# A change to a kernel

A Trainium2 kernel in raw Bass. Each change is traced through the code before it is run; then its result is given, and at the end why.

## The inputs

From the reference program:

~~~python
kernel_name = 'mk_metaformer_d1_conv_nchw256_r2_0886f8'
~~~

The reference program's inputs, by name, type and shape:

~~~text
x: float32 [16, 128, 32, 32]
L0_conv_w_qkv: float32 [768, 128]
L0_conv_w_out: float32 [128, 256]
L0_conv_b_out: float32 [128]
L0_ffn_Wr: float32 [128, 8]
L0_ffn_br: float32 [8]
L0_ffn_W1: float32 [8, 128, 128]
L0_ffn_b1: float32 [8, 128]
L0_ffn_g1: float32 [8, 128]
L0_ffn_be1: float32 [8, 128]
L0_ffn_m1: float32 [8, 128]
L0_ffn_v1: float32 [8, 128]
L0_ffn_W2: float32 [8, 128, 128]
L0_ffn_b2: float32 [8, 128]
L0_ffn_g2: float32 [8, 128]
L0_ffn_be2: float32 [8, 128]
L0_ffn_m2: float32 [8, 128]
L0_ffn_v2: float32 [8, 128]
L0_ffn_Wo: float32 [8, 128, 128]
L0_ffn_bo: float32 [8, 128]
~~~

## The kernel

This version passes the check below. Parts that the changes do not touch are left out, as marked.

~~~python
from contextlib import ExitStack
import numpy as np
import concourse.bass as bass
from concourse import mybir
F32 = mybir.dt.float32
F32R = mybir.dt.float32r
ALU = mybir.AluOpType
ACT = mybir.ActivationFunctionType
AX = mybir.AxisListType
IMAGES, C, SIDE = 16, 128, 32
PIXELS = SIDE * SIDE
CHUNKS = PIXELS // 128
HEADS, HEAD_DIM = 8, 32
LATENT = HEADS * HEAD_DIM
EXPERTS, HIDDEN = 8, 128
BANK = 512
LN_C_EPS, LN_T_EPS, BN_EPS = 1e-6, 1e-5, 1e-3
G1, V1, B1, M1, BE1, G2, V2, B2, M2, BE2 = range(10)
# ... lines 19 to 25 stand in the diff
def at(t, n):
    return isinstance(t, int) and t == n
def metaformer_kernel(nc, x, w_qkv, w_out, b_out, Wr, br, W1, W2, Wo, small, bo, ident_in, heads_in, out):
    SLOTS = IMAGES * EXPERTS
    L3_LAG = 4
    RING = 4
    SPREAD = 2
# ... lines 33 to 39 stand in the diff
            return ctx.enter_context(nc.sbuf_tensor(name, shape, dt))
        def sem(name):
            return ctx.enter_context(nc.semaphore(name))
        psum = ctx.enter_context(nc.psum_tensor("psum", [128, 8, BANK], F32))
        def banks(first, n):
            return psum[:, first:first + n, :].rearrange("p b n -> p (b n)")
        w_hi = sb("w_hi", [128, 3, EXPERTS, 128], F32R)
        w_lo = sb("w_lo", [128, 3, EXPERTS, 128], F32R)
        ident = sb("ident", [128, 128])
# ... lines 49 to 51 left out
        bo_sb = sb("bo_sb", [EXPERTS, C])
        bo_full = sb("bo_full", [EXPERTS, C])
        wr_sb = sb("wr_sb", [C, EXPERTS])
        br_sb = sb("br_sb", [128, EXPERTS])
        feat = sb("feat", [128, CHUNKS, C])
        route_all = sb("route_all", [128, EXPERTS, PIXELS])
# ... lines 58 to 74 left out
        x1T = sb("x1T", [128, CHUNKS, C])
        ln_wait = sb("ln_wait", [128, CHUNKS])
        const = sb("const", [128, len(CONSTANTS), CHUNKS])
        x_in = [route_all[:, p] for p in (6, 7)]
        x_res = [sb(f"x_res{p}", [C, PIXELS]) for p in range(2)]
        xnT = [as_tokens(n) for n in (4, 5)]
        sb("spacer", [128, 48])
        xn_hi = [sb(f"xn_hi{p}", [C, PIXELS], F32R) for p in range(2)]
        xn_lo = [sb(f"xn_lo{p}", [C, PIXELS], F32R) for p in range(2)]
# ... lines 84 to 89 left out
        gT = sb("gT", [C, LATENT])
        ctxT = sb("ctxT", [128, 2, 128])
        y_sb = sb("y_sb", [128, 2, C])
# ... lines 93 to 99 stand in the diff
        k_out = [p_k, p_tok]
        p_late = banks(6, 2)
        ident_loaded, small_loaded = sem("ident_loaded"), sem("small_loaded")
        attn_w = sem("attn_w")
        expert_w = sem("expert_w")
# ... lines 105 to 119 stand in the diff
        rsum_done, y_moved, stats1_done, m_lo_done = sem("rsum_done"), sem("y_moved"), sem("stats1_done"), sem("m_lo_done")
        x1_done, xn_lo_done, stats2_done, norm2_first = sem("x1_done"), sem("xn_lo_done"), sem("stats2_done"), sem("norm2_first")
# ... lines 122 to 127 left out
        ln_done = [sem(f"ln_done{k}") for k in range(2)]
        norm1_done, norm2_last, feat_done = sem("norm1_done"), sem("norm2_last"), sem("feat_done")
# ... lines 130 to 155 left out
        xs_in = [sb(f"xs_in{p}", [C, PIXELS]) for p in range(2)]
        xs_hi = [sb(f"xs_hi{p}", [C, PIXELS], F32R) for p in range(2)]
# ... lines 158 to 167 left out
        xs_loaded = [sem(f"xs_loaded{p}") for p in range(2)]
# ... lines 169 to 172 left out
        turned, feat_moved, logits_done, step_done = sem("turned"), sem("feat_moved"), sem("logits_done"), sem("step_done")
# ... lines 174 to 176 left out
        l1_done, l2_done, l3_done = sem("l1_done"), sem("l2_done"), sem("l3_done")
# ... lines 178 to 181 left out
        xs_hi_done, xs_lo_done, x1_biased, out_done = sem("xs_hi_done"), sem("xs_lo_done"), sem("x1_biased"), sem("out_done")
        def slots(engine, slot, begin=BRIDGED):
            period = 2 * EXPERTS
# ... lines 185 to 191 stand in the diff
            for s in range(first + trips * period, SLOTS + L3_LAG):
                slot(s, s % period, s // EXPERTS)
        def exists(s):
            return not isinstance(s, int) or 0 <= s < SLOTS
        block = ctx.enter_context(nc.Block())
        @block.sync
        def _(sp):
            sp.dma_start(x_in[0], x[0]).then_inc(in_loaded[0], 16)
            sp.dma_start(small_sb[:], small).then_inc(small_loaded, 16)
            sp.dma_start(ident[:], ident_in).then_inc(ident_loaded, 16)
# ... lines 202 to 206 left out
            sp.dma_start(bo_sb[:], bo).then_inc(expert_w, 16)
            sp.dma_start(wr_sb[:], Wr).then_inc(expert_w, 16)
# ... lines 209 to 214 stand in the diff
                    sp.wait_ge(tx_done, t + 2)
# ... lines 216 to 238 stand in the diff
            sp.wait_ge(routeT_moved, 1)
            sp.dma_start(route_dram, routeT[:]).then_inc(route_stored, 16)
            sp.wait_ge(route_stored, 16)
            for e in range(SPREAD, EXPERTS):
# ... lines 243 to 255 stand in the diff
                sp.dma_start(x_res[p][:], x1_dram[b]).then_inc(x1_loaded[p], 16)
            with sp.Fori(0, IMAGES // 2 - 1) as i:
# ... lines 258 to 269 left out
        def _(pe):
            pe.wait_ge(ident_loaded, 16)
            def step(t, p, s, a, b, c, f, d):
# ... lines 273 to 276 left out
                if at(t, 0):
                    shift_weights()
                if c:
                    pe.wait_ge(g_moved, t)
                    for j in range(2):
                        half = slice(128 * j, 128 * (j + 1))
                        mm = pe.matmul(p_g[:, 256 + 128 * j:256 + 128 * (j + 1)], wvT[:, half], gT[:, half], start=True, stop=True)
                    mm.then_inc(ctx_done, 1)
                if f:
                    pe.wait_ge(x1_done, t - 1)
                    turn(p_chan, lambda n: x_res[p][:, 128 * n:128 * (n + 1)]).then_inc(x1t_done, 1)
                if b:
                    turn_e(t, 0, 0)
                if c:
                    pe.wait_ge(ctx_moved, t)
# ... lines 292 to 299 stand in the diff
                        wait(pe, copy1_done, t + 2)
# ... lines 301 to 306 stand in the diff
                if at(t, -2):
                    pe.wait_ge(attn_w, 4 * 16)
                    for k in range(4):
                        pe.transpose(p_chan[:, 128 * k:128 * (k + 1)], wqkv_sb[:, 2 + k, :], ident[:])
                    for j in range(2):
                        mm = pe.transpose(p_chan[:, BANK + 128 * j:BANK + 128 * (j + 1)],
                                          wout_sb[:, 128 * j:128 * (j + 1)], ident[:])
                    mm.then_inc(wT_done, 1)
                if at(t, 0):
                    turn_e(t, 0, 1)
                if at(t, -1):
# ... lines 318 to 320 left out
                    spread_scales(p_chan, S1)
                if a:
                    pe.wait_ge(norm1_done, t + 2)
                    if at(t, -1):
                        pe.wait_ge(norm1_first, 1)
                    if b:
# ... lines 327 to 336 stand in the diff
                    shifts_through_wo()
                if c:
                    pe.wait_ge(m_lo_done, t)
                    if f:
                        pe.wait_ge(copy2_done, t - 1)
                    else:
                        pe.wait_ge(w1_shifted, 1)
                    add_m(q)
# ... lines 345 to 353 stand in the diff
                    add_g(t, p, 1, 1)
            def add_m(q):
                for n in range(2):
                    px = slice(BANK * n, BANK * (n + 1))
                    pe.matmul(p_chan[:, px], mT_hi[:], xn_hi[q][:, px], start=True, stop=False)
# ... lines 359 to 369 stand in the diff
                mm.then_inc(bcast_done, 1)
            def shift_weights():
                pe.wait_ge(scaled, 2)
                for e in range(EXPERTS):
                    pe.matmul(p_chan[:, 128 * e:128 * (e + 1)], minus_mean[:], w_raw[:, 0, e, :], start=True, stop=False)
                    mm = pe.matmul(p_chan[:, 128 * e:128 * (e + 1)], cols[:, T1, e:e + 1].to_broadcast([128, 128]), ident[:],
                                   start=False, stop=True)
                mm.then_inc(shift_done, 1)
            def shifts_through_wo():
                pe.wait_ge(t2_ready, 1)
                for e in range(EXPERTS):
                    mm = pe.matmul(p_g[0:EXPERTS, 256:384], t2_diag[:].rearrange("p e f -> p (e f)")[:, 8 * e:8 * (e + 1)],
                                   w_raw[:, 2, e, :], start=e == 0, stop=e == EXPERTS - 1)
                mm.then_inc(wo_t2_done, 1)
            def turn(dst, chunk):
                return turn_part(dst, 128, chunk)
            def turn_part(dst, rows, chunk):
                for n in range(CHUNKS):
                    mm = pe.transpose(dst[0:rows, 128 * n:128 * (n + 1)], chunk(n), ident[:])
                return mm
            def k_half(t, p, j):
# ... lines 391 to 400 stand in the diff
                        mm = pe.matmul(k_out[j][:, px], w[:, half], xs[p][:, px],
                                       start=w is wkT_hi and xs is xn_hi, stop=xs is xn_lo)
                    mm.then_inc(k_done, 1)
            def turn_e(t, j, h):
                if h == 0:
                    pe.wait_ge(exp_done, 2 * t + j + 1)
                wait(pe, e_moved, 4 * t + 2 * j + h)
                for n in range(4):
                    chunk = 4 * h + n
                    mm = pe.transpose(p_e[:, 128 * n:128 * (n + 1)], ek[j][:, 128 * chunk:128 * (chunk + 1)], ident[:])
                mm.then_inc(e_done, 1)
            def add_g(t, p, j, h):
                pe.wait_ge(e_moved, 4 * t + 2 * j + h + 1)
                if isinstance(t, int) and t == j == h == 0:
                    pe.wait_ge(bo_full_done, 1)
                for n in range(4):
                    chunk = 4 * h + n
                    mm = pe.matmul(p_g[:, 128 * j:128 * (j + 1)], xnT[p][:, chunk, :], ekT[j][:, chunk, :],
# ... lines 419 to 428 left out
            def half_layer1(dst, s, n):
                px = slice(BANK * n, BANK * (n + 1))
                for w, part in ((w_hi, xs_hi[0]), (w_lo, xs_hi[0]), (w_hi, xs_lo[0])):
                    mm = pe.matmul(dst[:, px], w[:, 0, s, :], part[:, px], start=w is w_hi and part is xs_hi[0],
                                   stop=part is xs_lo[0], skip_group_check=True)
                return mm
            def layer1_into(dst, s):
                layer(dst, 0, s, xs_hi[0], xs_lo[0], True, True).then_inc(l1_done, 1)
            def layer1(s, k, image):
                e, p = k % EXPERTS, k // EXPERTS
                if e == 0:
                    pe.wait_ge(xs_lo_done, image + 1)
                wait(pe, h1_lo_done, s - 1)
                layer(z1[k % 2], 0, e, xs_hi[p], xs_lo[p], True, True).then_inc(l1_done, 1)
            def layer2(s, k):
                pe.wait_ge(h1_lo_done, s + 1)
                if isinstance(s, int) and s <= EARLY:
                    wait(pe, z2_moved, s)
# ... lines 447 to 449 left out
            def layer3(s, k, image):
# ... lines 451 to 456 left out
                if isinstance(s, int) and s == SLOTS - 1 + L3_LAG:
# ... lines 458 to 467 left out
            turn(p_tok, lambda n: x_res[0][:, 128 * n:128 * (n + 1)]).then_inc(x1t_done, 1)
            pe.wait_ge(g_moved, IMAGES)
            for j in range(2):
                half = slice(128 * j, 128 * (j + 1))
# ... lines 472 to 507 stand in the diff
            pe.wait_ge(feat_moved, 1)
# ... lines 509 to 516 stand in the diff
            pe.wait_ge(h1_lo_done, 5)
            turn(p_k, lambda n: route[:, n, 1:2].to_broadcast([128, 128])).then_inc(spread, 1)
            pe.wait_ge(routeT_moved, 1)
            for n in range(2):
# ... lines 521 to 524 left out
            layer1_into(p_late, 5)
# ... lines 526 to 531 left out
            def slot(s, k, image):
                if exists(s):
                    layer1(s, k, image)
                if exists(s - 1):
# ... lines 536 to 540 left out
        def _(act):
            def expert_weights_high(k):
                nc.scalar.copy(w_hi[:, k].rearrange("p e h -> p (e h)"),
                               w_raw[:, k].rearrange("p e h -> p (e h)")).then_inc(w_hi_done, 1)
            def step(t, p, s, a, b, c, f, d):
                q = 1 - p
                if c:
                    act.wait_ge(g_done, t)
                    wait(act, ctx_done, t - 1)
                    nc.scalar.copy(gT[:], p_g[:, 0:LATENT]).then_inc(g_moved, 1)
# ... lines 551 to 554 left out
                if f:
                    act.wait_ge(x1t_done, t - 1)
                    wait(act, norm2_first, t - 2)
                    wait(act, norm2_last, t - 2)
# ... lines 559 to 570 stand in the diff
                    if at(t, -1):
                        act.wait_ge(norm1_first, 1)
                    nc.scalar.copy(xT[:], p_k).then_inc(copy1_done, 1)
                if at(t, -2):
                    act.wait_ge(wT_done, 1)
                    nc.scalar.copy(wkT_hi[:], p_chan[:, 0:LATENT]).then_inc(wk_hi_done, 1)
                if a:
# ... lines 578 to 597 stand in the diff
                                                   bias=ln[1][:, SHIFT, n:n + 1], scale=ln[1][:, RSTD, n:n + 1])
                    ins.then_inc(norm2_first, 1)
                if at(t, 0):
                    act.wait_ge(scaled, 2)
                    expert_weights_high(2)
                if at(t, 1):
# ... lines 604 to 614 stand in the diff
                nc.scalar.copy(ekT[j][:, 4 * h:4 * h + 4, :].rearrange("p n d -> p (n d)"), p_e).then_inc(e_moved, 1)
            def exp_half(t, p, j):
                act.wait_ge(negmax_done, 2 * t + j + 1)
                wait(act, e_done, 4 * t + 2 * j - 2)
                if j == 0:
                    wait(act, rsum_done, t - 1)
                nc.scalar.activation(ek[j], k_out[j], ACT.Exp, bias=negmax[:, j:j + 1],
                                     accum_out=sums[p][:, j:j + 1]).then_inc(exp_done, 1)
            def h1_high(s, k, src=None):
                r = k % 2
                act.wait_ge(l1_done, s + 1)
                wait(act, l2_done, s - 1)
                nc.scalar.activation(h1_hi[r][:], z1[r] if src is None else src, ACT.Relu).then_inc(h1_hi_done, 1)
            def z2_out(s):
                act.wait_ge(l2_done, s + 1)
                nc.scalar.copy(z2_early[s], z2).then_inc(z2_moved, 1)
            def h2_high(s, k):
                r = k % RING
                act.wait_ge(h2w_done, s + 1)
                wait(act, l3_done, s - RING + 1)
                nc.scalar.copy(h2_hi[r][:], h2w[r]).then_inc(h2_hi_done, 1)
# ... lines 636 to 638 left out
            nc.scalar.copy(gT[:], p_g[:, 0:LATENT]).then_inc(g_moved, 1)
            act.wait_ge(x1t_done, IMAGES - 1)
# ... lines 641 to 648 stand in the diff
            z2_out(0)
            act.wait_ge(x1t_done, IMAGES)
# ... lines 651 to 667 stand in the diff
            act.wait_ge(spread, 1)
            nc.scalar.copy(route_all[:, 0, :], p_late).then_inc(spread_moved[0], 1)
            act.wait_ge(spread, 2)
            nc.scalar.copy(route_all[:, 1, :], p_k).then_inc(spread_moved[1], 1)
            h2_high(0, 0)
            act.wait_ge(bias_done, 1)
            nc.scalar.copy(bias_out, y).then_inc(bias_moved, 1)
            h2_high(1, 1)
            h1_high(5, 5)
            h2_high(2, 2)
            h2_high(3, 3)
            def slot(s, k, image):
                if exists(s):
                    h1_high(s, k)
                if exists(s - 2):
# ... lines 683 to 689 stand in the diff
        @block.vector
        def _(dve):
# ... lines 692 to 696 left out
            def step(t, p, s, a, b, c, f, d):
                q = 1 - p
                if at(t, -1):
                    dve.wait_ge(ln_done[0], 1)
                    for n in range(norm1_split(0)):
                        ins = nc.vector.tensor_scalar(xnT[0][:, n, :], xT[:, n, :], ln[0][:, RSTD, n:n + 1],
                                                      ln[0][:, SHIFT, n:n + 1], ALU.mult, ALU.add)
                    ins.then_inc(norm1_first, 1)
                if at(t, -1):
                    dve.wait_ge(expert_w, 6 * 16)
                    for k, scales in ((1, p_late), (0, p_chan)):
                        dve.wait_ge(bcast_done, 2 - k)
                        nc.vector.tensor_tensor(flat[k], flat[k], scales, ALU.mult).then_inc(scaled, 1)
# ... lines 710 to 712 left out
                if c:
                    dve.wait_ge(ctx_done, t)
                    wait(dve, y_done, t - 1)
                    for j in range(2):
                        ins = nc.vector.tensor_tensor(ctxT[:, j, :], p_g[:, 256 + 128 * j:256 + 128 * (j + 1)], heads[:], ALU.mult)
                    ins.then_inc(ctx_moved, 1)
                    dve.wait_ge(exp_done, 2 * t)
# ... lines 720 to 722 left out
                    wait(dve, m_done, t - 1)
# ... lines 724 to 726 left out
                if at(t, 0):
                    dve.wait_ge(wo_t2_done, 1)
                    nc.vector.tensor_tensor(bo_full[:], p_g[0:EXPERTS, 256:384], bo_sb[:], ALU.add).then_inc(bo_full_done, 1)
                    dve.wait_ge(shift_done, 1)
                    dve.wait_ge(scaled, 2)
                    nc.vector.tensor_tensor(flat[0], flat[0], p_chan, ALU.add).then_inc(w1_shifted, 1)
                if c:
                    dve.wait_ge(m_hi_done, t)
                    nc.vector.tensor_tensor(mT_lo[:], p_g[:, 256:384], mT_hi[:].bitcast(F32), ALU.subtract).then_inc(m_lo_done, 1)
# ... lines 736 to 740 left out
                if a:
                    dve.wait_ge(xn_hi_done, t + 2)
                    nc.vector.tensor_tensor(xn_lo[q][:], p_tok, xn_hi[q][:].bitcast(F32), ALU.subtract).then_inc(xn_lo_done, 1)
# ... lines 744 to 747 left out
                if c:
                    dve.wait_ge(mx_done, t)
                    dve.wait_ge(res_loaded[q], 8 * t + (0 if q else 8))
                    nc.vector.scalar_tensor_tensor(out=x_res[q][:], in0=p_chan, scalar=bout_sb[:, 0:1], in1=x_res[q][:],
                                                   op0=ALU.add, op1=ALU.add).then_inc(x1_done, 1)
# ... lines 753 to 755 left out
                if at(t, 1):
                    low_part(2, 1)
                if at(t, 2):
                    low_part(1, 2)
                if at(t, 3):
                    low_part(0, 3)
                if at(t, -2):
                    dve.wait_ge(wk_hi_done, 1)
                    nc.vector.tensor_tensor(wkT_lo[:], p_chan[:, 0:LATENT], wkT_hi[:].bitcast(F32), ALU.subtract)
                    nc.vector.tensor_copy(wvT[:], p_chan[:, LATENT:2 * LATENT])
                    nc.vector.tensor_copy(woutT[:].rearrange("p j c -> p (j c)"), p_chan[:, BANK:BANK + LATENT]).then_inc(wT_moved, 1)
            def halves(k, tokens, image):
                halves_part(k, tokens, image, 0, CHUNKS).then_inc(stats_done[k], 1)
            def halves_part(k, tokens, image, first, last):
                dve.wait_ge((copy1_done, copy2_done)[k], image + 1)
                for n in range(first, last):
                    ins = nc.vector.bn_stats(st[k][:, n, :], tokens[:, n, :])
# ... lines 773 to 779 stand in the diff
                                                  ln[1][:, SHIFT, n:n + 1], ALU.mult, ALU.add)
                ins.then_inc(norm2_first, 1)
            def statistics(k, image, eps):
                h, o = st[k], ln[k]
                dve.wait_ge(stats_done[k], image + 1)
                wait(dve, ln_done[k], image)
                nc.vector.tensor_tensor(o[:, TWO_MEAN], h[:, :, 1], h[:, :, 4], ALU.add)
                nc.vector.tensor_tensor(o[:, DIFFERENCE], h[:, :, 1], h[:, :, 4], ALU.subtract)
                nc.vector.tensor_tensor(o[:, SQUARES], h[:, :, 2], h[:, :, 5], ALU.add).then_inc(sums_done[k], 1)
                dve.wait_ge(sums_done[k], image + 1)
                nc.vector.scalar_tensor_tensor(out=o[:, BETWEEN], in0=o[:, DIFFERENCE], scalar=0.25, in1=o[:, DIFFERENCE],
                                               op0=ALU.mult, op1=ALU.mult)
                nc.vector.tensor_scalar(o[:, MINUS_MEAN], o[:, TWO_MEAN], -0.5, None, ALU.mult)
                nc.vector.tensor_scalar(o[:, WITHIN], o[:, SQUARES], 1.0 / C, eps, ALU.mult, ALU.add).then_inc(terms_done[k], 1)
                dve.wait_ge(terms_done[k], image + 1)
                nc.vector.tensor_tensor(o[:, VARIANCE], o[:, WITHIN], o[:, BETWEEN], ALU.add).then_inc(var_done[k], 1)
            def head_max(t, j):
# ... lines 797 to 800 left out
                wait(dve, exp_done, 2 * t + j - 1)
                nc.vector.tensor_scalar(negmax[:, j:j + 1], rawmax[:, j, 0:1], rawmax[:, j, 1:2], -1.0,
                                        ALU.max, ALU.mult).then_inc(negmax_done, 1)
# ... lines 804 to 808 left out
            def weigh(s, k):
# ... lines 810 to 818 left out
                wait(dve, h2_hi_done, s - RING + 1)
                wait(dve, h2_lo_done, s - RING + 1)
                nc.vector.scalar_tensor_tensor(out=h2w[k % RING], in0=z, scalar=minus_t2[:, e:e + 1], in1=route_all[:, e, :],
                                               op0=ALU.max, op1=ALU.mult).then_inc(h2w_done, 1)
            def finish(b, p):
                dve.wait_ge(l3_done, EXPERTS * (b + 1))
                dve.wait_ge(x1_biased, b + 1)
                nc.vector.tensor_tensor(x_res[p][:], y, x_res[p][:], ALU.add).then_inc(out_done, 1)
# ... lines 827 to 831 left out
            ins.then_inc(ctx_moved, 1)
            dve.wait_ge(exp_done, 2 * IMAGES)
# ... lines 834 to 838 left out
            for j in range(2):
                ins = nc.vector.tensor_scalar(y_sb[:, j, :], p_g[:, 128 * j:128 * (j + 1)], rsum[:, j:j + 1], None, ALU.mult)
            ins.then_inc(y_moved, 1)
            halves_part(1, x1T, IMAGES - 2, 3, CHUNKS).then_inc(stats_done[1], 1)
            dve.wait_ge(m_hi_done, IMAGES)
            nc.vector.tensor_tensor(mT_lo[:], p_g[:, 256:384], mT_hi[:].bitcast(F32), ALU.subtract).then_inc(m_lo_done, 1)
# ... lines 845 to 847 left out
            nc.vector.scalar_tensor_tensor(out=x_res[1][:], in0=p_chan, scalar=bout_sb[:, 0:1], in1=x_res[1][:],
                                           op0=ALU.add, op1=ALU.add).then_inc(x1_done, 1)
            h1_low(1, 1, p_k)
            norm2_part(IMAGES - 2, x1T)
            halves(1, xT, IMAGES - 1)
            statistics(1, IMAGES - 1, LN_T_EPS)
# ... lines 854 to 860 stand in the diff
            dve.wait_ge(logits_done, 1)
            nc.vector.tensor_tensor(logits[:], p_late[:, 0:CHUNKS * EXPERTS].rearrange("p (n e) -> p n e", e=EXPERTS),
                                    br_sb[:].unsqueeze(1).to_broadcast([128, CHUNKS, EXPERTS]), ALU.add).then_inc(step_done, 1)
# ... lines 864 to 866 left out
            nc.vector.tensor_tensor(shifted[:], logits[:], top[:].unsqueeze(2).to_broadcast([128, CHUNKS, EXPERTS]),
                                    ALU.subtract).then_inc(step_done, 1)
            dve.wait_ge(grown_done, 1)
            nc.vector.tensor_reduce(total[:], grown[:], AX.X, ALU.add).then_inc(step_done, 1)
# ... lines 871 to 873 left out
            nc.vector.tensor_tensor(route[:], grown[:], share[:].unsqueeze(2).to_broadcast([128, CHUNKS, EXPERTS]),
                                    ALU.mult).then_inc(route_done, 1)
# ... lines 876 to 882 left out
            def slot(s, k, image):
                if k % EXPERTS == L3_LAG and exists(s - EXPERTS):
                    finish(image - 1, 1 - k // EXPERTS)
                if exists(s):
                    h1_low(s, k)
                if exists(s - 1):
# ... lines 889 to 891 left out
            for n in range(2):
                dve.wait_ge(l3_done, SLOTS + n)
                px = slice(BANK * n, BANK * (n + 1))
                nc.vector.tensor_tensor(x_res[1][:, px], y[:, px], x_res[1][:, px], ALU.add).then_inc(last_done, 1)
        @block.gpsimd
# ... lines 897 to 906 stand in the diff
                ins.then_inc(bn_step, 1)
                pool.wait_ge(bn_step, steps[0])
            pool.wait_ge(small_loaded, 16)
            for k, (g, v, b, m, be, s) in enumerate(((G1, V1, B1, M1, BE1, S1), (G2, V2, B2, M2, BE2, S2))):
                bn(nc.gpsimd.tensor_tensor(bn_std[:, k], small_sb[:, v], const[:, BN_EPS_K], ALU.add))
                bn(nc.gpsimd.tensor_tensor(bn_tmp[:, k], bn_std[:, k], const[:, MINUS_HALF], ALU.pow))
                bn(nc.gpsimd.tensor_tensor(cols[:, s], bn_tmp[:, k], small_sb[:, g], ALU.mult))
                bn(nc.gpsimd.tensor_tensor(bn_std[:, k], small_sb[:, b], small_sb[:, m], ALU.subtract))
                bn(nc.gpsimd.tensor_tensor(bn_tmp[:, k], bn_std[:, k], cols[:, s], ALU.mult))
                if k == 0:
                    bn(nc.gpsimd.tensor_tensor(bn_std[:, k], bn_tmp[:, k], small_sb[:, be], ALU.add))
                    bn(nc.gpsimd.tensor_tensor(cols[:, T1], bn_std[:, k], const[:, ONE_C], ALU.mult))
                else:
                    nc.gpsimd.tensor_tensor(t2[:], bn_tmp[:, k], small_sb[:, be], ALU.add).then_inc(cols_done, 1)
            pool.wait_ge(cols_done, 1)
            nc.gpsimd.tensor_tensor(minus_t2[:], t2[:], const[:, MINUS_ONE], ALU.mult)
            nc.gpsimd.tensor_copy(t2_diag[:, :, 0], t2[:]).then_inc(t2_ready, 1)
# ... lines 924 to 929 stand in the diff
            def norm(k, dst, src, chunks, done):
                nc.gpsimd.tensor_tensor(ln_wait[:], const[:, ONE_C], const[:, ONE_C], ALU.add)
                for n in chunks:
# ... lines 933 to 938 stand in the diff
            def h2_low(s, k):
# ... lines 940 to 942 left out
            def step(t, p, s, a, b, c, f, d):
                q = 1 - p
                if a:
                    pool.wait_ge(ln_done[0], t + 2)
                    wait(pool, g_done, t)
                    norm(0, xnT[q], xT, range(norm1_split(t + 1), CHUNKS), norm1_done)
                if d:
                    pool.wait_ge(norm2_first, t - 2)
# ... lines 951 to 967 stand in the diff
                nc.gpsimd.tensor_tensor(x_res[p][:], x_res[p][:], bias_out, ALU.add).then_inc(x1_biased, 1)
            def add_feature(image):
                pool.wait_ge(norm2_first, image + 1)
                pool.wait_ge(norm2_last, image + 1)
# ... lines 972 to 998 stand in the diff
           L0_ffn_be1, L0_ffn_m1, L0_ffn_v1, L0_ffn_W2, L0_ffn_b2, L0_ffn_g2, L0_ffn_be2, L0_ffn_m2, L0_ffn_v2,
# ... lines 1000 to 1005 left out
    arrays = {
        "x": np.asarray(x).reshape(IMAGES, C, PIXELS),
        "w_qkv": np.asarray(L0_conv_w_qkv),
        "w_out": np.asarray(L0_conv_w_out),
        "b_out": np.asarray(L0_conv_b_out).reshape(C, 1),
# ... lines 1011 to 1027 left out
~~~

## The check

Each version is built for the chip and then run in the instruction-level simulator with its race detector on. The run must end, and the outputs must be finite and agree with the reference within bounds. A version can fail by a data race, a semaphore race, a deadlock, NaN or inf, wrong values, a read of memory that it has not written, or a refusal by the build. The simulator fills memory that was never written with NaN and refuses most reads of bytes that still belong to an earlier tile.

## Change 1, to the kernel above

~~~diff
--- before.py
+++ after.py
@@ -19,7 +19,7 @@
 S1, T1, S2 = range(3)
 MINUS_HALF, BN_EPS_K, ONE_C, MINUS_ONE = range(4)
 CONSTANTS = {MINUS_HALF: -0.5, BN_EPS_K: BN_EPS, ONE_C: 1.0 / C, MINUS_ONE: -1.0}
-TWO_MEAN, DIFFERENCE, SQUARES, BETWEEN, MINUS_MEAN, WITHIN, VARIANCE, RSTD, SHIFT = range(9)
+TWO_MEAN, DIFFERENCE, SQUARES, BETWEEN, MINUS_MEAN, WITHIN, VARIANCE, SHIFT, RSTD = range(9)
 def wait(engine, semaphore, count):
     if not isinstance(count, int) or count > 0:
         engine.wait_ge(semaphore, count)
@@ -33,7 +33,7 @@
     BRIDGED = 6
     EARLY = 4
     x1_dram = nc.dram_tensor("x1_scratch", [IMAGES, C, PIXELS], F32, kind="Internal").ap()
-    xn2_dram = nc.dram_tensor("xn2_scratch", [IMAGES, C, PIXELS], F32, kind="Internal").ap()
+    rows_dram = nc.dram_tensor("rows_scratch", [IMAGES, 1, 2 * PIXELS], F32, kind="Internal").ap()
     route_dram = nc.dram_tensor("route_scratch", [EXPERTS, PIXELS], F32, kind="Internal").ap()
     with ExitStack() as ctx:
         def sb(name, shape, dt=F32):
@@ -93,7 +93,9 @@
         mT_hi = sb("mT_hi", [C, C], F32R)
         mT_lo = sb("mT_lo", [C, C], F32R)
         xn2T = sb("xn2T", [128, CHUNKS, C])
-        xn2 = [sb(f"xn2_{p}", [C, PIXELS]) for p in range(2)]
+        rows_out = [sb(f"rows_out{p}", [2 * CHUNKS, 128]) for p in range(2)]
+        row_bias = sb("row_bias", [2 * CHUNKS, 1])
+        rows = sb("rows", [128, 2 * PIXELS])
         st = [sb(f"st{k}", [128, CHUNKS, 6]) for k in range(2)]
         ln = [sb(f"ln{k}", [128, 9, CHUNKS]) for k in range(2)]
         p_tok, p_chan, p_k, p_e, p_g = banks(0, 2), banks(2, 2), banks(4, 2), banks(6, 1), banks(7, 1)
@@ -105,15 +107,17 @@
         in_loaded = [sem(f"in_loaded{p}") for p in range(2)]
         res_loaded = [sem(f"res_loaded{p}") for p in range(2)]
         x1_stored = [sem(f"x1_stored{p}") for p in range(2)]
-        xn2_stored = [sem(f"xn2_stored{p}") for p in range(2)]
+        rows_stored, rows_loaded = [sem(f"rows_stored{p}") for p in range(2)], sem("rows_loaded")
+        rows_turned, rows_moved = sem("rows_turned"), sem("rows_moved")
+        xs_scaled, xs_made = sem("xs_scaled"), sem("xs_made")
         const_set = sem("const_set")
         wT_done, wk_hi_done, wT_moved = sem("wT_done"), sem("wk_hi_done"), sem("wT_moved")
         bn_step, cols_done, bcast_done, scaled = sem("bn_step"), sem("cols_done"), sem("bcast_done"), sem("scaled")
         shift_done, w1_shifted, w_hi_done, w_split = sem("shift_done"), sem("w1_shifted"), sem("w_hi_done"), sem("w_split")
         k_done, ctx_done, tx_done, y_done = sem("k_done"), sem("ctx_done"), sem("tx_done"), sem("y_done")
         m_done, mx_done, e_done, g_done = sem("m_done"), sem("mx_done"), sem("e_done"), sem("g_done")
-        xnt_done, x1t_done, xn2t_done = sem("xnt_done"), sem("x1t_done"), sem("xn2t_done")
-        xn2_moved, exp_done, m_hi_done = sem("xn2_moved"), sem("exp_done"), sem("m_hi_done")
+        xnt_done, x1t_done, last_turned = sem("xnt_done"), sem("x1t_done"), sem("last_turned")
+        exp_done, m_hi_done = sem("exp_done"), sem("m_hi_done")
         e_moved, xn_hi_done = sem("e_moved"), sem("xn_hi_done")
         copy1_done, copy2_done = sem("copy1_done"), sem("copy2_done")
         g_moved, max_done, negmax_done, ctx_moved = sem("g_moved"), sem("max_done"), sem("negmax_done"), sem("ctx_moved")
@@ -185,7 +189,7 @@
             first = L3_LAG + EXPERTS
             for s in range(begin, first):
                 slot(s, s, s // EXPERTS)
-            trips = (SLOTS - first) // period
+            trips = (SLOTS - first) // period - 1
             with engine.Fori(0, trips) as i:
                 for k in range(first, first + period):
                     slot(period * i + k, k % period, 2 * i + k // EXPERTS)
@@ -209,6 +213,12 @@
             sp.dma_start(br_sb[:], br).then_inc(expert_w, 16)
             for k, w in enumerate((W1, W2, Wo)):
                 sp.dma_start(w_raw[:, k], w.rearrange("e c h -> c e h")).then_inc(expert_w, 16)
+            def load_rows(b):
+                sp.wait_ge(xs_made, b)
+                sp.dma_start(rows[:], rows_dram[b, 0:1, :].to_broadcast([128, 2 * PIXELS])).then_inc(rows_loaded, 16)
+            def store_rows(image, q):
+                sp.wait_ge(rows_moved, image + 1)
+                sp.dma_start(rows_dram[image].rearrange("o (r c) -> (o r) c", c=128), rows_out[q][:]).then_inc(rows_stored[q], 16)
             def step(t, p, s, a, b, c, f, d):
                 q = 1 - p
                 if not isinstance(t, int) or -1 <= t < IMAGES - 3:
@@ -216,23 +226,26 @@
                     sp.dma_start(x_in[q], x[t + 3]).then_inc(in_loaded[q], 16)
                 if at(t, IMAGES - 3):
                     for r in range(2):
-                        sp.wait_ge(xn2_stored[r], 16)
-                        sp.dma_start(xs_in[r][:], xn2_dram[r]).then_inc(xs_loaded[r], 16)
+                        sp.wait_ge(rows_stored[r], 16)
+                        sp.wait_ge(x1_stored[r], 16)
+                        if r == 0:
+                            sp.dma_start(rows[:], rows_dram[0, 0:1, :].to_broadcast([128, 2 * PIXELS])).then_inc(rows_loaded, 16)
+                        sp.dma_start(xs_in[r][:], x1_dram[r]).then_inc(xs_loaded[r], 16)
                 if b:
                     if not isinstance(t, int) or t >= 2:
                         sp.wait_ge(x1t_done, t - 1)
                         sp.wait_ge(x1_stored[p], 8 * t - 8 * p)
                     sp.dma_start(x_res[p][:], x[t]).then_inc(res_loaded[p], 16)
                 if d:
-                    sp.wait_ge(xn2_moved, t - 2)
-                    sp.dma_start(xn2_dram[t - 3], xn2[q][:]).then_inc(xn2_stored[q], 16)
+                    store_rows(t - 3, q)
                 if c:
                     sp.wait_ge(x1_done, t)
                     sp.dma_start(x1_dram[t - 1], x_res[q][:]).then_inc(x1_stored[q], 16)
+                if at(t, IMAGES - 2):
+                    load_rows(1)
             rounds(sp, step)
             for image in range(IMAGES - 3, IMAGES):
-                sp.wait_ge(xn2_moved, image + 1)
-                sp.dma_start(xn2_dram[image], xn2[image % 2][:]).then_inc(xn2_stored[image % 2], 16)
+                store_rows(image, image % 2)
                 if image == IMAGES - 3:
                     sp.wait_ge(x1_done, IMAGES)
                     sp.dma_start(x1_dram[IMAGES - 1], x_res[1][:]).then_inc(x1_stored[1], 16)
@@ -243,13 +256,14 @@
                 sp.dma_start(route_all[:, e, :], route_dram[e:e + 1, :].to_broadcast([128, PIXELS])).then_inc(route_loaded[e], 16)
             for p in range(2):
                 sp.wait_ge(x1_stored[p], 16 * (IMAGES // 2))
-                sp.wait_ge(xn2_stored[p], 16 * (IMAGES // 2))
+                sp.wait_ge(rows_stored[p], 16 * (IMAGES // 2))
                 sp.wait_ge(x1t_done, IMAGES)
                 sp.dma_start(x_res[p][:], x1_dram[p]).then_inc(x1_loaded[p], 16)
             def load(b, p):
                 sp.wait_ge(xs_lo_done, b - 1)
                 sp.wait_ge(xs_hi_done, b - 1)
-                sp.dma_start(xs_in[p][:], xn2_dram[b]).then_inc(xs_loaded[p], 16)
+                sp.dma_start(xs_in[p][:], x1_dram[b]).then_inc(xs_loaded[p], 16)
+                load_rows(b)
                 sp.wait_ge(out_done, b - 1)
                 sp.dma_start(out[b - 2], x_res[p][:]).then_inc(out_stored[p], 16)
                 sp.wait_ge(out_stored[p], 8 * b - 8 * p)
@@ -292,8 +306,12 @@
                     for j in range(2):
                         mm = pe.matmul(p_g[:, 128 * j:128 * (j + 1)], ctxT[:, j, :], woutT[:, j, :], start=True, stop=True)
                     mm.then_inc(y_done, 1)
-                if d and not s:
-                    turn_xn2(t - 3, p_k)
+                if at(t, IMAGES - 2):
+                    turn_e(t, 0, 1)
+                if at(t, IMAGES - 1):
+                    pe.wait_ge(exp_done, 2 * IMAGES)
+                    pe.wait_ge(xs_lo_done, 1)
+                    half_layer1(p_tok, 0, 0)
                 if s:
                     pe.wait_ge(in_loaded[p], 8 * t + (24 if p else 32))
                     if not b:
@@ -301,6 +319,8 @@
                     turn(p_k, lambda n: x_in[p][:, 128 * n:128 * (n + 1)]).then_inc(tx_done, 1)
                 if c:
                     pe.wait_ge(y_moved, t)
+                    if d:
+                        turn_rows(t - 3)
                     for j in range(2):
                         mm = pe.matmul(p_g[:, 256:384], wqkv_sb[:, j, :], y_sb[:, j, :], start=j == 0, stop=j == 1)
                     mm.then_inc(m_done, 1)
@@ -327,10 +347,8 @@
                         pe.wait_ge(exp_done, 2 * t + 2)
                     turn(p_tok, lambda n: xnT[q][:, n, :]).then_inc(xnt_done, 1)
                 if at(t, IMAGES - 1):
-                    pe.wait_ge(exp_done, 2 * IMAGES)
-                    pe.wait_ge(xs_lo_done, 1)
-                    layer1_into(p_tok, 0)
-                if b and not at(t, 0):
+                    half_layer1(p_tok, 0, 1).then_inc(l1_done, 1)
+                if b and not at(t, 0) and not at(t, IMAGES - 2):
                     turn_e(t, 0, 1)
                 if at(t, -1):
                     pe.wait_ge(scaled, 1)
@@ -345,9 +363,6 @@
                 if b:
                     add_g(t, p, 0, 0)
                     turn_e(t, 1, 0)
-                    if d and s:
-                        pe.wait_ge(copy1_done, t + 3)
-                        turn_xn2(t - 3, p_k)
                     add_g(t, p, 0, 1)
                     turn_e(t, 1, 1)
                     add_g(t, p, 1, 0)
@@ -359,11 +374,12 @@
                     pe.matmul(p_chan[:, px], mT_hi[:], xn_lo[q][:, px], start=False, stop=False)
                     mm = pe.matmul(p_chan[:, px], mT_lo[:], xn_hi[q][:, px], start=False, stop=True)
                 mm.then_inc(mx_done, 1)
-            def turn_xn2(image, dst):
-                pe.wait_ge(norm2_first, image + 1)
-                pe.wait_ge(norm2_last, image + 1)
-                wait(pe, xn2_moved, image)
-                turn(dst, lambda n: xn2T[:, n, :]).then_inc(xn2t_done, 1)
+            def turn_rows(image):
+                pe.wait_ge(ln_done[1], image + 1)
+                pe.wait_ge(ctx_moved, image + 3 if not isinstance(image, int) else min(image + 3, IMAGES))
+                wait(pe, rows_moved, image)
+                pe.transpose(p_g[0:2 * CHUNKS, 384:512], ln[1][:, SHIFT:RSTD + 1, :].rearrange("p k n -> p (k n)"),
+                             ident[:]).then_inc(rows_turned, 1)
             def spread_scales(dst, col):
                 for e in range(EXPERTS):
                     mm = pe.transpose(dst[:, 128 * e:128 * (e + 1)], cols[:, col, e:e + 1].to_broadcast([128, 128]), ident[:])
@@ -391,10 +407,7 @@
                 half = slice(128 * j, 128 * (j + 1))
                 if j == 0:
                     pe.wait_ge(xn_lo_done, t + 1)
-                    if isinstance(t, int) and t <= 3:
-                        pe.wait_ge(copy1_done, t + 2)
-                    else:
-                        pe.wait_ge(xn2_moved, t - 3)
+                    pe.wait_ge(copy1_done, IMAGES if at(t, IMAGES - 1) else t + 2)
                 for n in range(2):
                     px = slice(BANK * n, BANK * (n + 1))
                     for w, xs in ((wkT_hi, xn_hi), (wkT_lo, xn_hi), (wkT_hi, xn_lo)):
@@ -472,36 +485,36 @@
                 mm = pe.matmul(p_g[:, 256 + 128 * j:256 + 128 * (j + 1)], wvT[:, half], gT[:, half], start=True, stop=True)
             mm.then_inc(ctx_done, 1)
             pe.wait_ge(x1_done, IMAGES - 1)
-            turn_xn2(IMAGES - 3, p_chan)
             pe.wait_ge(ctx_moved, IMAGES)
             for j in range(2):
                 mm = pe.matmul(p_g[:, 128 * j:128 * (j + 1)], ctxT[:, j, :], woutT[:, j, :], start=True, stop=True)
             mm.then_inc(y_done, 1)
             half_layer1(p_k, 1, 0)
             pe.wait_ge(y_moved, IMAGES)
+            turn_rows(IMAGES - 3)
             for j in range(2):
                 mm = pe.matmul(p_g[:, 256:384], wqkv_sb[:, j, :], y_sb[:, j, :], start=j == 0, stop=j == 1)
             mm.then_inc(m_done, 1)
             half_layer1(p_k, 1, 1).then_inc(l1_done, 1)
             pe.wait_ge(m_lo_done, IMAGES)
-            pe.wait_ge(xn2_moved, IMAGES - 2)
             add_m(1)
             pe.wait_ge(copy2_done, IMAGES - 1)
             layer2(0, 0)
             pe.wait_ge(x1_done, IMAGES)
             turn(p_late, lambda n: x_res[1][:, 128 * n:128 * (n + 1)]).then_inc(x1t_done, 1)
             layer2(1, 1)
-            turn_xn2(IMAGES - 2, p_chan)
+            turn_rows(IMAGES - 2)
             pe.wait_ge(h1_lo_done, 2)
             layer1_into(p_k, 2)
             pe.wait_ge(feat_done, IMAGES - 1)
-            pe.wait_ge(xn2_moved, IMAGES - 1)
             turn(p_chan, lambda n: feat[:, n, :]).then_inc(turned, 1)
             pe.wait_ge(copy2_done, IMAGES)
             layer1_into(p_late, 3)
             layer2(2, 2)
             pe.wait_ge(feat_most_moved, 1)
-            turn_xn2(IMAGES - 1, p_chan)
+            pe.wait_ge(norm2_first, IMAGES)
+            pe.wait_ge(norm2_last, IMAGES)
+            turn(p_chan, lambda n: xn2T[:, n, :]).then_inc(last_turned, 1)
             pe.wait_ge(h1_lo_done, 3)
             layer1_into(p_k, 4)
             pe.wait_ge(h1_lo_done, 4)
@@ -509,8 +522,8 @@
             for n in range(CHUNKS):
                 mm = pe.matmul(p_late[:, EXPERTS * n:EXPERTS * (n + 1)], featT[:, 128 * n:128 * (n + 1)], wr_sb[:], start=True, stop=True)
             mm.then_inc(logits_done, 1)
+            turn_rows(IMAGES - 1)
             layer2(3, 3)
-            pe.wait_ge(xn2_moved, IMAGES)
             pe.wait_ge(route_done, 1)
             turn_part(p_chan, EXPERTS, lambda n: route[:, n, :]).then_inc(routeT_done, 1)
             turn(p_late, lambda n: route[:, n, 0:1].to_broadcast([128, 128])).then_inc(spread, 1)
@@ -559,12 +572,12 @@
                     nc.scalar.copy(x1T[:], p_chan).then_inc(copy2_done, 1)
                 if c:
                     act.wait_ge(m_done, t)
+                    if d:
+                        move_rows(t - 3, q)
                     wait(act, mx_done, t - 1)
                     nc.scalar.copy(mT_hi[:], p_g[:, 256:384]).then_inc(m_hi_done, 1)
                 if b:
                     move_e(t, 0, 1)
-                if d and not s:
-                    xn2_out(t - 3, q, p_k)
                 if s:
                     act.wait_ge(tx_done, t + 3)
                     wait(act, norm1_done, t + 2)
@@ -578,20 +591,15 @@
                     act.wait_ge(xnt_done, t + 2)
                     wait(act, mx_done, t)
                     nc.scalar.copy(xn_hi[q][:], p_tok).then_inc(xn_hi_done, 1)
-                for r in range(2):
-                    if at(t, IMAGES - 2 + r):
-                        if r:
-                            h1_high(0, 0, p_tok)
-                        act.wait_ge(xs_loaded[r], 16)
-                        nc.scalar.copy(xs_hi[r][:], xs_in[r][:]).then_inc(xs_hi_done, 1)
+                if at(t, IMAGES - 1):
+                    h1_high(0, 0, p_tok)
                 if b:
                     move_e(t, 1, 0)
-                    if d and s:
-                        xn2_out(t - 3, q, p_k)
                     move_e(t, 1, 1)
+                if at(t, IMAGES - 2):
+                    first_xs_high(0)
                 if f and not at(t, IMAGES - 1):
                     act.wait_ge(ln_done[1], t - 1)
-                    wait(act, xn2t_done, t - 2)
                     wait(act, feat_done, t - 2)
                     for n in range(norm2_split(t - 2)):
                         ins = nc.scalar.activation(xn2T[:, n, :], x1T[:, n, :], ACT.Identity,
@@ -604,11 +612,15 @@
                     expert_weights_high(1)
                     act.wait_ge(w1_shifted, 1)
                     expert_weights_high(0)
-            def xn2_out(image, q, src):
-                act.wait_ge(xn2t_done, image + 1)
+            def move_rows(image, q):
+                act.wait_ge(rows_turned, image + 1)
                 if not isinstance(image, int) or image >= 2:
-                    act.wait_ge(xn2_stored[q], 8 * image - 8 * q)
-                nc.scalar.activation(xn2[q][:], src, ACT.Copy, bias=1.0).then_inc(xn2_moved, 1)
+                    act.wait_ge(rows_stored[q], 8 * image - 8 * q)
+                nc.scalar.activation(rows_out[q][:], p_g[0:2 * CHUNKS, 384:512], ACT.Identity,
+                                     bias=row_bias[:, 0:1]).then_inc(rows_moved, 1)
+            def first_xs_high(b):
+                act.wait_ge(xs_made, b + 1)
+                nc.scalar.copy(xs_hi[b][:], xs_in[b][:]).then_inc(xs_hi_done, 1)
             def move_e(t, j, h):
                 act.wait_ge(e_done, 4 * t + 2 * j + h + 1)
                 wait(act, g_done, t)
@@ -641,8 +653,8 @@
             act.wait_ge(norm2_first, IMAGES - 2)
             act.wait_ge(norm2_last, IMAGES - 2)
             nc.scalar.copy(x1T[:], p_tok).then_inc(copy2_done, 1)
-            xn2_out(IMAGES - 3, 1, p_chan)
             act.wait_ge(m_done, IMAGES)
+            move_rows(IMAGES - 3, 1)
             act.wait_ge(mx_done, IMAGES - 1)
             nc.scalar.copy(mT_hi[:], p_g[:, 256:384]).then_inc(m_hi_done, 1)
             h1_high(1, 1, p_k)
@@ -651,17 +663,17 @@
             act.wait_ge(norm1_done, IMAGES)
             nc.scalar.copy(xT[:], p_late).then_inc(copy2_done, 1)
             z2_out(1)
-            xn2_out(IMAGES - 2, 0, p_chan)
+            move_rows(IMAGES - 2, 0)
             h1_high(2, 2)
             act.wait_ge(turned, 1)
             nc.scalar.mul(feat_most[:], p_chan, 1.0 / IMAGES).then_inc(feat_most_moved, 1)
             h1_high(3, 3)
             z2_out(2)
             h1_high(4, 4)
-            act.wait_ge(feat_moved, 1)
-            xn2_out(IMAGES - 1, 1, p_chan)
+            first_xs_high(1)
             act.wait_ge(step_done, 3)
             nc.scalar.activation(grown[:].rearrange("p n e -> p (n e)"), shifted[:].rearrange("p n e -> p (n e)"), ACT.Exp).then_inc(grown_done, 1)
+            move_rows(IMAGES - 1, 1)
             z2_out(3)
             act.wait_ge(routeT_done, 1)
             nc.scalar.copy(routeT[:], y[0:EXPERTS, :]).then_inc(routeT_moved, 1)
@@ -683,7 +695,7 @@
                     h2_high(s - 2, k - 2)
                 if k % EXPERTS == 4 and exists(s + EXPERTS):
                     p = 1 - k // EXPERTS
-                    act.wait_ge(xs_loaded[p], 8 * image + (16 if p else 24))
+                    act.wait_ge(xs_made, image + 2)
                     wait(act, l1_done, s - 4)
                     nc.scalar.copy(xs_hi[p][:], xs_in[p][:]).then_inc(xs_hi_done, 1)
             slots(act, slot)
@@ -773,7 +785,6 @@
                 return ins
             def norm2_part(image, tokens):
                 dve.wait_ge(ln_done[1], image + 1)
-                dve.wait_ge(xn2t_done, image)
                 dve.wait_ge(feat_done, image)
                 for n in range(norm2_split(image)):
                     ins = nc.vector.tensor_scalar(xn2T[:, n, :], tokens[:, n, :], ln[1][:, RSTD, n:n + 1],
@@ -854,7 +865,7 @@
             h1_low(2, 2)
             norm2_part(IMAGES - 1, xT)
             h1_low(3, 3)
-            dve.wait_ge(xn2t_done, IMAGES)
+            dve.wait_ge(last_turned, 1)
             dve.wait_ge(feat_most_moved, 1)
             nc.vector.scalar_tensor_tensor(out=featT, in0=p_chan, scalar=1.0 / IMAGES, in1=feat_most[:],
                                            op0=ALU.mult, op1=ALU.add).then_inc(feat_moved, 1)
@@ -897,10 +908,12 @@
         def _(pool):
             nc.gpsimd.memset(minus_mean[:], -1.0 / 128).then_inc(const_set, 1)
             nc.gpsimd.memset(feat[:], 0.0).then_inc(const_set, 1)
+            nc.gpsimd.memset(row_bias[:], 0.0).then_inc(const_set, 1)
             nc.gpsimd.memset(t2_diag[:], 0.0).then_inc(const_set, 1)
             for k, value in CONSTANTS.items():
                 nc.gpsimd.memset(const[:, k], value).then_inc(const_set, 1)
-            pool.wait_ge(const_set, 3 + len(CONSTANTS))
+            pool.wait_ge(const_set, 4 + len(CONSTANTS))
+            nc.gpsimd.memset(row_bias[0:CHUNKS], 1.0).then_inc(const_set, 1)
             steps = [0]
             def bn(ins):
                 steps[0] += 1
@@ -924,6 +937,8 @@
             def statistics(k, image):
                 o = ln[k]
                 pool.wait_ge(var_done[k], image + 1)
+                if k == 1:
+                    wait(pool, rows_turned, image)
                 nc.gpsimd.tensor_tensor(o[:, RSTD], o[:, VARIANCE], const[:, MINUS_HALF], ALU.pow).then_inc(rstd_done[k], 1)
                 pool.wait_ge(rstd_done[k], image + 1)
                 nc.gpsimd.tensor_tensor(o[:, SHIFT], o[:, MINUS_MEAN], o[:, RSTD], ALU.mult).then_inc(ln_done[k], 1)
@@ -933,6 +948,13 @@
                     ins = nc.gpsimd.tensor_scalar(dst[:, n, :], src[:, n, :], ln[k][:, RSTD, n:n + 1], ln[k][:, SHIFT, n:n + 1],
                                                   ALU.mult, ALU.add)
                 ins.then_inc(done, 1)
+            def scale_xs(b, p):
+                pool.wait_ge(xs_loaded[p], 8 * b + (8 if p else 16))
+                pool.wait_ge(rows_loaded, 16 * b + 16)
+                nc.gpsimd.tensor_tensor(xs_in[p][:], xs_in[p][:], rows[:, PIXELS:], ALU.mult).then_inc(xs_scaled, 1)
+            def shift_xs(b, p):
+                pool.wait_ge(xs_scaled, b + 1)
+                nc.gpsimd.tensor_tensor(xs_in[p][:], xs_in[p][:], rows[:, 0:PIXELS], ALU.add).then_inc(xs_made, 1)
             def split_low(b, p):
                 pool.wait_ge(xs_hi_done, b + 1)
                 nc.gpsimd.tensor_tensor(xs_lo[p][:], xs_in[p][:], xs_hi[p][:].bitcast(F32), ALU.subtract).then_inc(xs_lo_done, 1)
@@ -951,17 +973,19 @@
                     pool.wait_ge(norm2_last, t - 2)
                     wait(pool, feat_done, t - 3)
                     nc.gpsimd.tensor_tensor(feat[:], feat[:], xn2T[:], ALU.add).then_inc(feat_done, 1)
+                if at(t, IMAGES - 2):
+                    scale_xs(0, 0)
+                    shift_xs(0, 0)
                 if f:
                     statistics(1, t - 2)
+                    if at(t, IMAGES - 2):
+                        split_low(0, 0)
                     pool.wait_ge(ln_done[1], t - 1)
-                    wait(pool, xn2t_done, t - 2)
                     wait(pool, feat_done, t - 2)
                     norm(1, xn2T, x1T, range(norm2_split(t - 2), CHUNKS), norm2_last)
                 if s:
                     wait(pool, norm1_done, t + 2)
                     statistics(0, t + 2)
-                if at(t, IMAGES - 2):
-                    split_low(0, 0)
             rounds(pool, step)
             def bias_x1(b, p):
                 pool.wait_ge(x1_loaded[p], 8 * b + (8 if p else 16))
@@ -972,27 +996,31 @@
                 pool.wait_ge(feat_done, image)
                 nc.gpsimd.tensor_tensor(feat[:], feat[:], xn2T[:], ALU.add).then_inc(feat_done, 1)
             add_feature(IMAGES - 3)
-            split_low(1, 1)
+            scale_xs(1, 1)
             for image, tokens in ((IMAGES - 2, x1T), (IMAGES - 1, xT)):
                 statistics(1, image)
                 pool.wait_ge(ln_done[1], image + 1)
-                pool.wait_ge(xn2t_done, image)
                 pool.wait_ge(feat_done, image)
                 norm(1, xn2T, tokens, range(norm2_split(image), CHUNKS), norm2_last)
                 if image == IMAGES - 2:
                     add_feature(image)
+            shift_xs(1, 1)
+            split_low(1, 1)
             h2_low(0, 0)
             h2_low(1, 1)
             h2_low(2, 2)
             pool.wait_ge(bias_moved, 1)
-            bias_x1(0, 0)
             h2_low(3, 3)
             def slot(s, k, image):
                 if exists(s - 2):
                     h2_low(s - 2, k - 2)
+                if k % EXPERTS == 1 and exists(s + EXPERTS):
+                    scale_xs(image + 1, 1 - k // EXPERTS)
+                if k % EXPERTS == 3 and exists(s + EXPERTS):
+                    shift_xs(image + 1, 1 - k // EXPERTS)
                 if k % EXPERTS == 5 and exists(s + EXPERTS):
                     split_low(image + 1, 1 - k // EXPERTS)
-                if k % EXPERTS == 1 and exists(s):
+                if k % EXPERTS == 7 and exists(s):
                     bias_x1(image, k // EXPERTS)
             slots(pool, slot)
 def kernel(x, L0_conv_w_qkv, L0_conv_w_out, L0_conv_b_out, L0_ffn_Wr, L0_ffn_br, L0_ffn_W1, L0_ffn_b1, L0_ffn_g1,
~~~

### Trace

1. The diff in order:
- Constants: SHIFT becomes 7, RSTD 8.
- DRAM: `rows_dram` [16,1,2048] replaces `xn2_dram`.
- SBUF: `rows_out` x2 [16,128], `row_bias` [16,1] and `rows` [128,2048] replace two `xn2` buffers.
- Semaphores: `rows_stored`, `rows_loaded`, `rows_turned`, `rows_moved`, `xs_scaled`, `xs_made` and `last_turned` are new.
- `trips` drops by one.
- SP: `store_rows` and `load_rows` are added; `xs_in` is loaded from `x1_dram`.
- PE: `turn_rows` writes `p_g[0:16, 384:512]`; `turn_xn2` goes, apart from one feature turn counted on `last_turned`; the first layer-1 product is split in two.
- ACT: `move_rows` and `first_xs_high` replace `xn2_out`.
- DVE: waits on `xn2t_done` go.
- Pool: `row_bias` memsets, a `rows_turned` wait in `statistics`, `scale_xs` and `shift_xs`, with `split_low` and `bias_x1` moved.

2. Is the arithmetic the same? `ln[1][:, SHIFT:RSTD + 1, :]` is [128,2,8], flattened to 16 columns and transposed to [16,128]. Rows 0..7 are shift, 8..15 are rstd. The store lays them in DRAM as 1024 shifts, then 1024 rstds. `scale_xs` multiplies by `rows[:, PIXELS:]`, and `shift_xs` adds `rows[:, 0:PIXELS]`. `row_bias` is 1 on rows 0..7, replacing the old `bias=1.0`. The result is x1*rstd + shift + 1, as before.

3. `row_bias`: the first memsets are minus_mean, feat, row_bias and t2_diag plus four constants, so 8 = `4 + len(CONSTANTS)`. The partial memset follows that wait. ACT first reads it after `rows_turned`, which follows `ln_done[1]` from a much later Pool instruction. Pool ran many completed `bn` waits after the memset, and core 0, which serves those partitions, runs its shares in order. The value is there.

4. The loop: (128-12)//16 = 7, now 6. The symbolic slots are 12..107 and the Python ones after them 108..131. At s=9, image=1 gives `scale_xs(2, 0)`, with waits of 32 on `xs_loaded[0]` and 48 on `rows_loaded`: two loads and three loads. At s=57, image=7 gives `scale_xs(8, 0)`. At s=113 it gives `scale_xs(15, 1)`. At s=121, `exists(129)` is false. The shortened loop prevents a symbolic slot from asking for image 16.

5. Row storage: image 0 uses q=0 at t=3. `move_rows` for image 13 waits for `rows_stored[1]` at 96, the six stores of images 1..11. The single `rows` buffer is reloaded only after `xs_made >= b`, so after its last reader. At t=13 SP waits 16 on `rows_stored[r]` and on `x1_stored[r]` before reading images 0 and 1.

6. Does the t=14 chain cycle? SP waits `xs_made` 1. Pool gets `xs_loaded` and `rows_loaded` from t=13, then scales and shifts. ACT's `first_xs_high(0)` follows, then `split_low(0, 0)`. Before the split, `statistics(1, 12)` waits for 12 row turns; PE performs number 12 at t=14 from `ln_done[1] >= 12`, set in the previous step. No printed edge leads back.

7. PSUM in the steady step, t=5: PE waits `y_moved` 5 and `ctx_moved` 5, turns image 2 into bank 7, then writes m at columns 256:384. ACT waits `m_done` before `move_rows`, so it does not read the bank beside the m products. PE reaches `add_g` only behind `m_lo_done` 5, which follows `m_hi_done`, issued on ACT after `move_rows`. The bank changes hands cleanly. In the tail, image 13 has the same protection through `m_done` 16 and `m_lo_done` 16.

8. Image 14: what else owns bank 7? `p_late = banks(6, 2)` covers banks 6 and 7, and `p_g` is bank 7. So `p_g[0:16, 384:512]` is `p_late[0:16, 896:1024]`. PE's tail is:
`turn(p_late, lambda n: x_res[1]...).then_inc(x1t_done, 1)`
`layer2(1, 1)`
`turn_rows(IMAGES - 2)`.
The first line puts image 15's x1 tokens into p_late, with chunk 7 at 896:1024. ACT must still do `nc.scalar.copy(xT[:], p_late).then_inc(copy2_done, 1)`. Which wait holds `turn_rows` until that copy ends?

9. Its waits are `ln_done[1] >= 15`, `ctx_moved >= 16` and `rows_moved >= 14`. The last is `move_rows(13)`, earlier on ACT than the copy. `ctx_moved` 16 is older still. `ln_done[1]` 15 is Pool's statistics of image 14, whose tokens came with `copy2_done` 15. DVE runs `norm2_part(IMAGES - 2, x1T)`, which needs `ln_done` 15, before `halves(1, xT, IMAGES - 1)`, the first DVE step to need `copy2_done` 16. Thus `ln_done` 15 cannot imply the copy.

10. Does the intervening `layer2(1, 1)` imply it? Its printed waits are `h1_lo_done >= 2` and `z2_moved >= 1`. `h1_low(1, 1, p_k)` comes before `norm2_part(14)`, and `z2_out(0)` stands on ACT before the xT copy. Neither implies the copy. Lines 447 to 449 are left out and are not guessed at. PE's `pe.wait_ge(copy2_done, IMAGES)` comes later, before `layer1_into(p_late, 3)`. The removed `turn_xn2` wrote `p_chan`, so this write to bank 7 is new. The PSUM page of the Trainium skill says that a TensorE write and a ScalarE read of one bank and quadrant together collide, with wrong data possible. Here the very bytes overlap.

11. Image 15: `turn_rows(15)` follows `h1_lo_done` 4 and the logits, so layer 3's use of bank 7 is over. ACT issues `move_rows(IMAGES - 1, 1)` after the `grown` activation. DVE can reach `route_done` from `grown_done` alone. PE then issues `turn(p_late, ... route[:, n, 0:1] ...)`, whose last chunks rewrite bank 7, with no wait on `rows_moved` 16. Its `layer2(3, 3)` needs only `h1_lo_done` 4 and `z2_moved` 3, which come before. This is a second unordered pair.

12. Remaining places: `half_layer1(p_tok, 0, 0)` follows `exp_done` 32 and `xs_lo_done` 1, so p_tok and its operands are covered. `first_xs_high(1)` waits `xs_made` 2, reached after Pool's image-15 norm, which needs only `turn_rows(14)`. SBUF grows by about 1 KiB; the total cannot be formed.

13. The counts and values hold, and no cycle is visible. The decisive finding is that `turn_rows(14)` writes into p_late while ACT's copy to xT is unordered with it; the image-15 move against the route turn comes later. The expected failure is a reported PSUM data race, ahead of any value comparison.

Verdict before the run: it fails with a data race (chance of passing: 7 in 100).

### Result

The version failed with a data race.

~~~text
PsumBankConflict: PSUM bank conflict (core 0): PE WRITE(psum) and the earlier Activation READ(psum) both use PSUM bank 7, partitions 0-31, and nothing orders them: the earlier instruction is Activation instruction #237 and engine PE is only synchronized with Activation instructions through #236.
Prior Instruction I-3131 : ACT TensorCopy wait:S[norm1_done]>=16 out=[dt.float32@xT_set:[[1024, 128], [1, 1024]]] in=[dt.float32@psum_set+3072:[[4096, 128], [1, 1024]]]  update:S[copy2_done]++1
Current Instruction I-1498 :  PE Matmult wait:S[rows_moved]>=14 out=[dt.float32@psum_set+3968:[[4096, 16], [1, 128]]] in=[dt.float32@ident_set:[[128, 128], [1, 128]], dt.float32@ln1_set+56:[[72, 128], [1, 16]]] start_tensor_calc=True stop_tensor_calc=True is_transpose=True tile_size=(128, 32) tile_position=(0, 0)  update:S[rows_turned]++1
~~~

## Trying a fix

Steps 8 to 10 found it: Activation #237 is the `xT` copy, I-1498 `turn_rows(IMAGES - 2)`. PE must wait for `copy2_done` 16. Step 11's route turn needs `rows_moved` 16. Likewise `layer1_into(p_late, 3)` can overwrite image 14's rows before ACT moves them: `rows_moved` 15.

~~~diff
--- before.py
+++ after.py
@@ -504,4 +504,5 @@
             turn(p_late, lambda n: x_res[1][:, 128 * n:128 * (n + 1)]).then_inc(x1t_done, 1)
             layer2(1, 1)
+            pe.wait_ge(copy2_done, IMAGES)
             turn_rows(IMAGES - 2)
             pe.wait_ge(h1_lo_done, 2)
@@ -509,5 +510,5 @@
             pe.wait_ge(feat_done, IMAGES - 1)
             turn(p_chan, lambda n: feat[:, n, :]).then_inc(turned, 1)
-            pe.wait_ge(copy2_done, IMAGES)
+            pe.wait_ge(rows_moved, IMAGES - 1)
             layer1_into(p_late, 3)
             layer2(2, 2)
@@ -527,4 +528,5 @@
             pe.wait_ge(route_done, 1)
             turn_part(p_chan, EXPERTS, lambda n: route[:, n, :]).then_inc(routeT_done, 1)
+            pe.wait_ge(rows_moved, IMAGES)
             turn(p_late, lambda n: route[:, n, 0:1].to_broadcast([128, 128])).then_inc(spread, 1)
             pe.wait_ge(h1_lo_done, 5)
~~~

Each PE write to bank 7 in the tail now follows ACT's last read of it. The new risk is a cycle: the `xT` copy needs only earlier PE work, `z2_out(1)` follows `layer2(1, 1)`, and both row moves need turns issued before the waits and earlier stores, so none shows. A second fault in the shortened slot loop or behind left-out lines remains possible; passing is likely. Chance of passing: 84 in 100.

The patched version passed the check.

The run confirms that the three waits together satisfy the check without deadlock; it tests none alone, and the patched version was not run on a chip. They cure the fault, with the change kept whole. PE gives up running `layer1_into(p_k, 2)` beside the `xT` copy. The forecast's "needs only earlier PE work" is false: that copy also waits for `norm1_done` 16. The printed code shows no further place to mend. That `layer1_into(p_late, 5)` follows ACT's copy of `p_late` into `route_all[:, 0, :]`, as the forecast's "Each PE write" implies, rests on left-out lines; only the pass bears it out.

## Why change 1 failed

The deciding rule is the Trainium skill's PSUM page: two engines on one bank and quadrant need an order, and the chip does not arbitrate. Before the change, this tail turn wrote `p_chan`, and `copy2_done` 16 stood before the next write to `p_late`.

On a chip (not run) an overlap raises the collision error with wrong reads, and an early transpose overwrites tokens before they are copied.

The trace in hindsight. The cause was reached properly. Steps 8 to 10 decided it: the overlap at 896:1024, then each wait tested against the copy. The result confirms the missing order despite the left-out lines of `layer2` that step 10 set aside.

Step 12 is false in "which needs only `turn_rows(14)`": Pool's image-15 work also waits for `var_done[1]` 16 and `feat_done` 15. Step 11 is also false in "layer 3's use of bank 7": `h1_lo_done` 4 covers `layer1_into(p_late, 3)`, the layer-1 product of slot 3, while layer 3 gathers in `y`, likely `p_chan`, since the route turn into `p_chan` is copied out of `y`.

The second pair in step 11 is real by the code (not run alone); the patched version closes it with `pe.wait_ge(rows_moved, IMAGES)`. The trace missed a third: `layer1_into(p_late, 3)` against `move_rows(IMAGES - 2, 0)`, closed by `pe.wait_ge(rows_moved, IMAGES - 1)`. The patched version's pass settles that step 6's chain does not deadlock.

To carry over. When a TensorE write moves to another PSUM bank, list every view that covers that bank, here `p_g`, `p_late` and `z1[1]`. At each call, the unrolled tail included, check that waits, direct or chained, order the write after the other engines' last access to that bank and quadrant, and the new reader before or after each access there by another engine, reads included, and before any later write that overwrites its bytes.
